# A change to a kernel

A Trainium2 kernel in raw Bass. Each change is traced through the code before it is run; then its result is given, and at the end why.

## The inputs

From the reference program:

~~~python
kernel_name = 'mk_seq_postln_d2_jaxref_r4_6f1f05'
~~~

The reference program's inputs, by name, type and shape:

~~~text
L0_attn_x: float32 [1, 2048, 512]
L0_attn_Wq: float32 [512, 512]
L0_attn_Wk: float32 [512, 512]
L0_attn_Wv: float32 [512, 512]
L0_attn_Wo: float32 [512, 512]
L0_attn_lq1: float32 [16]
L0_attn_lk1: float32 [16]
L0_attn_lq2: float32 [16]
L0_attn_lk2: float32 [16]
L0_ffn_G: float32 [512, 8]
L0_ffn_gate_w: float32 [8, 64, 512]
L0_ffn_up_w: float32 [8, 64, 512]
L0_ffn_down_w: float32 [8, 512, 64]
L0_ffn_lora_A: float32 [8, 16, 512]
L0_ffn_lora_B: float32 [8, 512, 16]
L1_attn_W_in: float32 [8512, 512]
L1_attn_conv_w: float32 [4352, 1, 4]
L1_attn_conv_b: float32 [4352]
L1_attn_dt_bias: float32 [64]
L1_attn_A_log: float32 [64]
L1_attn_D_param: float32 [64]
L1_attn_norm_w: float32 [4096]
L1_attn_W_out: float32 [512, 4096]
L1_ffn_w_gate: int8 [512, 2048]
L1_ffn_w_up: int8 [512, 2048]
L1_ffn_w_down: int8 [2048, 512]
L1_ffn_s_gate: float32 [2048]
L1_ffn_s_up: float32 [2048]
L1_ffn_s_down: float32 [512]
~~~

## The kernel

This version passes the check below. Parts that the changes do not touch are left out, as marked.

~~~python
import math
from contextlib import ExitStack
import concourse.bass as bass
from concourse import mybir
F32 = mybir.dt.float32
F32R = mybir.dt.float32r
BF16 = mybir.dt.bfloat16
ALU = mybir.AluOpType
ACT = mybir.ActivationFunctionType
AX = mybir.AxisListType
ds = bass.ds
P = 128
T = 2048
E = 512
# ... lines 15 to 19 left out
NEG = -3.0e38
# ... lines 21 to 24 left out
def constants(nc, g):
    made = g.sem("constants_made")
    with nc.Block() as block:
        @block.gpsimd
        def _(pool):
            pool.memset(g.ident[:, :], 0.0).then_inc(made, 1)
            pool.memset(g.identb[:, :], 0.0).then_inc(made, 1)
# ... lines 32 to 34 left out
            for m in (g.ident, g.identb):
                pool.affine_select(out=m[:, :], in_=m[:, :], compare_op=ALU.not_equal, fill=1.0, base=0,
                                   pattern=[[-1, P]], channel_multiplier=1).then_inc(made, 1)
            pool.affine_select(out=g.causal[:, :], in_=g.causal[:, :], compare_op=ALU.is_ge, fill=NEG, base=0,
                               pattern=[[-1, P]], channel_multiplier=1).then_inc(made, 1)
            pool.affine_select(out=g.causalT[:, :], in_=g.causalT[:, :], compare_op=ALU.is_ge, fill=NEG, base=0,
                               pattern=[[1, P]], channel_multiplier=-1).then_inc(made, 1)
# ... lines 42 to 47 left out
def qkv(nc, g, xT, Wq, Wk, Wv, QD, KD):
    with ExitStack() as ctx:
        sb = lambda name, shape, dt=F32: ctx.enter_context(nc.sbuf_tensor(name, shape, dt))
# ... lines 51 to 66 left out
        with nc.Block() as block:
# ... lines 68 to 108 left out
            def _(dve):
# ... lines 110 to 120 left out
                for n, (w, m, c) in enumerate(outs):
# ... lines 122 to 124 left out
                    dve.scalar_tensor_tensor(out=sl[:, n % NS, :], in0=ps[n % 8][:, :], scalar=(HD ** -0.5, 1.0)[w],
                                             in1=sh[:, n % NS, :].bitcast(F32), op0=ALU.mult,
# ... lines 127 to 151 left out
def attention(nc, g, QD, KD, lams):
# ... lines 153 to 169 left out
    with ExitStack() as ctx:
        sb = lambda name, shape, dt=F32: ctx.enter_context(nc.sbuf_tensor(name, shape, dt))
# ... lines 172 to 187 left out
        pb = [ctx.enter_context(nc.psum_tensor(f"prob_scores{i}", [P, 2, CHUNK], F32)) for i in range(2)]
        po = ctx.enter_context(nc.psum_tensor("times_v", [P, CHUNK], F32))
        tp = ctx.enter_context(nc.psum_tensor("turned_out", [P, 4, P], F32))
        setup, lam_in, lam, lam_sum, lam_exp = (g.sem("at_" + n) for n in ("setup", "lam_in", "lam", "lam_sum", "lam_exp"))
# ... lines 192 to 210 left out
        with nc.Block() as block:
            @block.gpsimd
            def _(pool):
                for b in range(2):
                    pool.memset(KS[b][:, :].bitcast(F32), 1.0).then_inc(setup, 1)
                for b in range(2):
                    pool.memset(VS[b][:, :, :, :], 0.0).then_inc(setup, 1)
                pool.memset(mp[:, :].bitcast(F32), 0.0).then_inc(setup, 1)
                pool.memset(part[:, :, :, :], NEG).then_inc(setup, 1)
                pool.wait_ge(setup, 6)
                for b in range(2):
                    for s in range(2):
                        pool.memset(VS[b][:, :, s, 64 * s + VD], 1.0).then_inc(setup, 1)
            @block.sync
            def _(sp):
                for n, v in enumerate(lams):
                    sp.dma_start(lv[:, n, :], v.partition_broadcast(P)).then_inc(lam_in, 16)
                sp.wait_ge(setup, 2)
# ... lines 229 to 242 left out
            def _(pe):
                def max_scores(b, base, n):
                    i, s, c = chunks[n]
                    w = min(CHUNK, (i + 1) * P - c * CHUNK)
                    pe.wait_ge(max_part, base + max(n - 1, 0))
# ... lines 248 to 250 left out
                    if c == i // 4:
                        mm = pe.matmul(pa[n % 2][:, w - P:w], g.identb[:, :], g.causal[:, :], start=False, stop=True,
# ... lines 253 to 257 left out
                def scores(p, b, u):
# ... lines 259 to 261 left out
                    for s in range(2):
# ... lines 263 to 265 left out
                        if j >= 4 * c:
                            mm = pe.matmul(pb[u % 2][:, s, 0:P], g.identb[:, :], g.causalT[:, :], start=False, stop=True,
# ... lines 268 to 291 left out
                pe.wait_ge(setup, 10)
# ... lines 293 to 338 left out
            def _(dve):
                def maxima(base, ns):
                    for n in ns:
                        i, s, c = chunks[n]
                        w = min(CHUNK, (i + 1) * P - c * CHUNK)
                        dve.wait_ge(max_scored, base + n + 1)
# ... lines 345 to 360 left out
                def combine(p, c):
# ... lines 362 to 366 left out
                    dve.tensor_scalar(r2[:, :], rL[:, :, 1], g.neg_lam[:, :], None, ALU.mult).then_inc(out_weight, 1)
                    dve.tensor_tensor(o1[:, :, :], tp[:, :, 0:VD], rL[:, :, 0].unsqueeze(2).to_broadcast([P, 4, VD]),
                                      ALU.mult).then_inc(out_weighed, 1)
                    dve.wait_ge(out_weight, n + 1)
                    dve.tensor_tensor(o2[:, :, :], tp[:, :, 64:64 + VD], r2[:, :].unsqueeze(2).to_broadcast([P, 4, VD]),
                                      ALU.mult).then_inc(out_read, 1)
# ... lines 373 to 376 left out
                for n in range(2):
                    dve.tensor_tensor(lp[:, n, :], lv[:, 2 * n, :], lv[:, 2 * n + 1, :], ALU.mult).then_inc(lam, 1)
# ... lines 379 to 386 left out
                dve.wait_ge(setup, 10)
# ... lines 388 to 424 left out
def rms_norm(nc, g, A):
    with ExitStack() as ctx:
        sb = lambda name, shape, dt=F32: ctx.enter_context(nc.sbuf_tensor(name, shape, dt))
# ... lines 428 to 431 left out
        with nc.Block() as block:
# ... lines 433 to 441 left out
            def _(dve):
# ... lines 443 to 448 left out
                dve.tensor_scalar(ms[:, :, :], ms[:, :, :], 1.0 / VD / c / c, LN_EPS / c / c, ALU.mult, ALU.add).then_inc(biased, 1)
# ... lines 450 to 452 left out
                for i in range(TT):
                    a = A[:, i, :].rearrange("p (h d) -> p h d", d=VD)
                    dve.tensor_tensor(a, a, ms[:, i, :].unsqueeze(2).to_broadcast([P, PAIRS, VD]), ALU.mult).then_inc(scaled, 1)
def turn(nc, g, X, xh, xl, mv=None, weights=None):
    tag = g.tag()
    split_after = {} if weights is None else {3 * n + 2: n for n in range(len(weights.items))}
    with ExitStack() as ctx:
# ... lines 460 to 463 left out
        with nc.Block() as block:
# ... lines 465 to 479 left out
            def _(dve):
# ... lines 481 to 486 left out
                for i in range(TT + ahead):
                    if mv is not None and i < TT:
                        dve.tensor_scalar(X[:, i, :], X[:, i, :], mv[:, i, 0:1], rstd[:, i:i + 1], ALU.subtract,
                                          ALU.mult).then_inc(normed, 1)
# ... lines 491 to 541 left out
EX = 8
# ... lines 543 to 545 left out
def moe(nc, g, X, xh, xl, W, mv):
    AR = EX * RANK + EX
    with ExitStack() as ctx:
        sb = lambda name, shape, dt=F32: ctx.enter_context(nc.sbuf_tensor(name, shape, dt))
# ... lines 550 to 557 left out
        with ExitStack() as inner:
# ... lines 559 to 561 left out
            with nc.Block() as block:
                @block.gpsimd
                def _(pool):
                    pool.memset(lower[:, :, :], 1.0).then_inc(made, 1)
                    pool.wait_ge(made, 1)
                    pool.affine_select(out=lower[:, :, :], in_=lower[:, :, :], compare_op=ALU.is_gt, fill=0.0, base=0,
                                       pattern=[[1, EX], [-1, EX]], channel_multiplier=0).then_inc(made, 1)
# ... lines 569 to 585 left out
                def _(dve):
# ... lines 587 to 590 left out
                    bc = lambda a: a.unsqueeze(2).to_broadcast([P, TT, EX])
# ... lines 592 to 599 left out
                    dve.tensor_tensor(ex[:, :, :], ex[:, :, :], bc(m[:, :]), ALU.mult).then_inc(step, 1)
                    dve.wait_ge(step, 5)
                    dve.wait_ge(made, 2)
                    si = ex[:, :, :].unsqueeze(3).to_broadcast([P, TT, EX, EX])
                    sj = ex[:, :, :].unsqueeze(2).to_broadcast([P, TT, EX, EX])
# ... lines 605 to 607 left out
                    dve.tensor_tensor(ties[:, :, :, :], ties[:, :, :, :],
                                      lower[:, :, :].unsqueeze(1).to_broadcast([P, TT, EX, EX]), ALU.mult).then_inc(step, 1)
# ... lines 610 to 614 left out
                    dve.scalar_tensor_tensor(out=w[:, :, :], in0=rank[:, :, :], scalar=1.5, in1=ex[:, :, :],
                                             op0=ALU.is_lt, op1=ALU.mult).then_inc(step, 1)
# ... lines 617 to 623 left out
        pb = lambda n, s: ctx.enter_context(nc.psum_tensor(n, s, F32))
# ... lines 625 to 629 left out
        with nc.Block() as block:
# ... lines 631 to 679 left out
            def _(dve):
                for i in range(TT + 2):
                    if i < TT:
                        dve.wait_ge(silu, i + 1)
                        dve.wait_ge(up, i + 1)
                        dve.tensor_tensor(sg[:, i % 2, :], sg[:, i % 2, :], pu[i % 2][:, :], ALU.mult).then_inc(mul, 1)
                        if i >= 2:
                            dve.wait_ge(turned, i - 1)
                        dve.tensor_tensor(lw[:, i % 2, :].rearrange("p (e r) -> p e r", r=RANK),
                                          lr[:, i, :].rearrange("p (e r) -> p e r", r=RANK),
                                          w[:, i, :].unsqueeze(2).to_broadcast([P, EX, RANK]), ALU.mult).then_inc(lweighed, 1)
                        dve.wait_ge(mul, i + 1)
                        dve.tensor_tensor(gt[:, i % 2, :].rearrange("p (e f) -> p e f", f=EF),
                                          sg[:, i % 2, :].rearrange("p (e f) -> p e f", f=EF),
                                          w[:, i, :].unsqueeze(2).to_broadcast([P, EX, EF]), ALU.mult).then_inc(gated, 1)
# ... lines 695 to 716 left out
CL = P
XO, BO, DTO = DI, 2 * DI, 2 * DI + 2 * NS
GH = 4
GROUPS = NH // GH
GC = GH * HP
GT = GC // P
HALVES = 2
HC = TT // HALVES
HT = HC * CL
KINDS = 4
def scan_inputs(nc, g, xh, xl, W, ch, dt_bias, A_log, D):
    with ExitStack() as ctx:
        sb = lambda name, shape, dt=F32: ctx.enter_context(nc.sbuf_tensor(name, shape, dt))
        raw = sb("si_raw", [P, 2, TAPS - 1 + T])
        acc = sb("si_acc", [P, 2, T])
        BT, CT = acc[:, 0, :], acc[:, 1, :]
# ... lines 733 to 739 left out
        with ExitStack() as inner:
            ps = [inner.enter_context(nc.psum_tensor(f"si_ps{b}", [P, CHUNK], F32)) for b in range(8)]
            with nc.Block() as block:
# ... lines 743 to 765 left out
                def _(act):
# ... lines 767 to 775 left out
                    for j in range(2):
                        act.activation(acc[:, j, :], acc[:, j, :], ACT.Silu).then_inc(silu, 1)
# ... lines 778 to 781 left out
                def _(dve):
# ... lines 783 to 786 left out
                    for tap in range(TAPS):
                        for j in range(2):
                            src = raw[:, j, tap:tap + T]
                            w = ch[:, DI // P + j, tap:tap + 1]
                            if tap == 0:
                                dve.tensor_scalar(acc[:, j, :], src, w, ch[:, DI // P + j, TAPS:TAPS + 1], ALU.mult,
                                                  ALU.add).then_inc(conv, 1)
                            else:
                                dve.wait_ge(conv, 2 * tap + j - 1)
                                dve.scalar_tensor_tensor(out=acc[:, j, :], in0=src, scalar=w, in1=acc[:, j, :],
                                                         op0=ALU.mult, op1=ALU.add).then_inc(conv, 1)
# ... lines 798 to 800 left out
        with nc.Block() as block:
# ... lines 802 to 806 left out
            def _(dve):
# ... lines 808 to 812 left out
                then(dve.tensor_tensor(z[:, :, :], z[:, :, :], bias[:, :].unsqueeze(1).to_broadcast([P, TT, NH]), ALU.add))
                then(dve.scalar_tensor_tensor(out=u, in0=zf, scalar=-1.0, in1=zf, op0=ALU.mult, op1=ALU.max))
# ... lines 815 to 817 left out
                then(dve.tensor_tensor(s, s, u, ALU.mult))
                then(dve.tensor_tensor(s2, s, s, ALU.mult))
                then(dve.tensor_scalar(q, s2, 1.0 / 15, None, ALU.mult))
                for k in (13, 11, 9, 7, 5, 3):
                    then(dve.scalar_tensor_tensor(out=q, in0=q, scalar=1.0 / k, in1=s2, op0=ALU.add,
                                                  op1=ALU.mult))
                then(dve.scalar_tensor_tensor(out=q, in0=q, scalar=1.0, in1=s, op0=ALU.add, op1=ALU.mult))
                then(dve.tensor_scalar(zf, zf, 0.0, None, ALU.max))
                then(dve.scalar_tensor_tensor(out=zf, in0=q, scalar=2.0, in1=zf, op0=ALU.mult, op1=ALU.add))
                then(dve.scalar_tensor_tensor(out=dA[:, :, :], in0=z[:, :, :], scalar=-1.0,
                                              in1=eA[:, :].unsqueeze(1).to_broadcast([P, TT, NH]), op0=ALU.mult, op1=ALU.mult))
        sm = sb("si_small", [P, GROUPS, HALVES, KINDS, HC, GH])
        upto, after, ones = sb("si_upto", [P, P]), sb("si_after", [P, P]), sb("si_ones", [P, P])
        made, summed, sexp, copied = g.sem("si_made"), g.sem("si_summed"), g.sem("si_sexp"), g.sem("si_copied")
        stored = g.sem("si_stored")
        with ExitStack() as inner:
            ps = [inner.enter_context(nc.psum_tensor(f"si_sum{b}", [P, HC, NH], F32)) for b in range(6)]
            with nc.Block() as block:
                @block.gpsimd
                def _(pool):
# ... lines 838 to 840 left out
                    pool.affine_select(out=upto[:, :], in_=upto[:, :], compare_op=ALU.is_ge, fill=0.0, base=0,
                                       pattern=[[1, P]], channel_multiplier=-1).then_inc(made, 1)
                    pool.affine_select(out=after[:, :], in_=after[:, :], compare_op=ALU.is_gt, fill=0.0, base=0,
                                       pattern=[[-1, P]], channel_multiplier=1).then_inc(made, 1)
# ... lines 845 to 852 left out
                def _(act):
                    for q in range(3):
                        for hf in range(HALVES):
                            act.wait_ge(summed, 2 * q + hf + 1)
                            act.activation(sm[:, :, hf, q + 1, :, :],
                                           ps[2 * q + hf][:, :, :].rearrange("p c (g h) -> p g c h", h=GH), ACT.Exp).then_inc(sexp, 1)
                @block.vector
                def _(dve):
                    for hf in range(HALVES):
                        dve.tensor_copy(sm[:, :, hf, 0, :, :],
                                        z[:, hf * HC:(hf + 1) * HC, :].rearrange("p c (g h) -> p g c h", h=GH)).then_inc(copied, 1)
# ... lines 864 to 872 left out
        Bt, CB = (raw[:, j, 0:T].rearrange("p (c n) -> p c n", n=P) for j in range(2))
        aprod, apart, apdone, acopy = g.sem("si_aprod"), g.sem("si_apart"), g.sem("si_apdone"), g.sem("si_acopy")
        bprod, bread, cprod, cread = g.sem("si_bprod"), g.sem("si_bread"), g.sem("si_cprod"), g.sem("si_cread")
        with ExitStack() as inner:
            ps = [inner.enter_context(nc.psum_tensor(f"si_at{b}", [P, 4, P], F32)) for b in range(8)]
            with nc.Block() as block:
# ... lines 879 to 908 left out
                def _(dve):
                    up = upto[:, :].unsqueeze(1).to_broadcast([P, 4, P])
                    for n in range(4):
                        sl = slice(n * CHUNK, (n + 1) * CHUNK)
                        dve.wait_ge(acopy, n + 1)
                        r = rest[:, n % 2, :]
                        dve.tensor_tensor(r, ps[n][0:NH, :, :].rearrange("p c l -> p (c l)"), a1[:, sl], ALU.subtract).then_inc(apart, 1)
                        dve.wait_ge(apart, 3 * n + 1)
                        dve.tensor_copy(a2[:, sl], r).then_inc(apart, 1)
                        dve.wait_ge(apart, 3 * n + 2)
                        dve.tensor_tensor(a3[:, sl], r, a2[:, sl], ALU.subtract).then_inc(apart, 1)
                    for n in range(4):
                        dve.wait_ge(cprod, n + 1)
                        dve.tensor_tensor(CB[:, 4 * n:4 * n + 4, :], ps[6 + n % 2][:, :, :], up, ALU.mult).then_inc(cread, 1)
                @block.sync
                def _(sp):
                    sp.wait_ge(apart, 12)
                    for n, a in enumerate((a1, a2, a3)):
                        sp.dma_start(D["sums"][n], a[:, :]).then_inc(apdone, 16)
                    sp.wait_ge(bread, 4)
                    sp.dma_start(D["B"], Bt).then_inc(apdone, 16)
                    sp.wait_ge(cread, 4)
                    sp.dma_start(D["CB"], CB).then_inc(apdone, 16)
                    sp.wait_ge(apdone, 80)
SLOTS = HC + 4
AK = 3 + 3 * GH
def scan_semaphores(g):
    names = ("x_first xin w_raw w_high w_low wo_raw wo_scaled wo_high wo_low sums_in small_in state_in state_out "
             "ip ip_read hist conv_step conv silu coef dcoef arg exped decay xt xdt xdd y_prod s_prod y_scaled y_sum "
             "s_decayed s_next yt gate_sum gated g_high g_sq g_low sq_add op op_added cleared setup acc_out").split()
    return {n: g.sem("sc_" + n) for n in names}
def scan_half(nc, g, hf, S, D, Wg, WoT, tables, hist, ssq_dram, acc_dram):
    NBK = HT // CHUNK
    CB4 = CHUNK // CL
    first = hf * GROUPS
    with ExitStack() as ctx:
        sb = lambda name, shape, dt=F32: ctx.enter_context(nc.sbuf_tensor(f"{name}_{hf}", shape, dt))
        pb = lambda name, shape: ctx.enter_context(nc.psum_tensor(f"{name}_{hf}", shape, F32))
        xh, xl = sb("sc_xh", [P, EK, HT], F32R), sb("sc_xl", [P, EK, HT], F32R)
        acc, ssq = sb("sc_acc", [P, HC, E]), sb("sc_ssq", [P, HT])
# ... lines 949 to 959 stand in the diff
        xT, zT = sb("sc_xT", [P, NBK, GT, CHUNK]), sb("sc_zT", [P, NBK, GT, CHUNK])
        M = [sb(f"sc_M{b}", [P, GH, CL]) for b in range(2)]
        xdt = [sb(f"sc_xdt{b}", [P, GH, HP]) for b in range(2)]
        xdd = [sb(f"sc_xdd{b}", [P, GH, HP]) for b in range(2)]
        ya = [sb(f"sc_y{b}", [P, GC]) for b in range(2)]
        st = [sb(f"sc_s{b}", [P, GC]) for b in range(2)]
        sd = sb("sc_sd", [P, GC])
        gx, sq = sb("sc_gx", [P, GT, 2 * CL]), sb("sc_sq", [P, GT, 2 * CL])
        gh = [sb(f"sc_gh{b}", [P, GT, 2 * CL], F32R) for b in range(2)]
        gl = [sb(f"sc_gl{b}", [P, GT, 2 * CL], F32R) for b in range(2)]
        p_ip = [pb(f"sc_pip{b}", [P, CHUNK]) for b in range(2)]
        p_arg, p_xt, p_y, p_s = pb("sc_parg", [P, GH, CL]), pb("sc_pxt", [P, GC]), pb("sc_py", [P, 2, GC]), pb("sc_ps", [P, GC])
        p_yt, p_op = pb("sc_pyt", [P, GT, 2, CL]), pb("sc_pop", [P, E])
        def wait(e, name, value):
            if not (isinstance(value, int) and value <= 0):
                e.wait_ge(S[name], value)
        q_ip = lambda G, blk, m: G * 8 + hf * 4 + blk * 4 + m
        q_cv = lambda G, blk, j: G * 4 + hf * 2 + blk * 2 + j
        q_st = lambda G, s: G * HC + s - GROUPS if hf else G * (HC - 1) + s - 1
        q_w = lambda G, m: G * 4 + hf * 4 + m
# ... lines 980 to 986 stand in the diff
                sp.dma_start(wr[:, :, :], Wg[0:1, :, :].rearrange("o (k p) n -> p (o k) n", p=P)).then_inc(S["w_raw"], 16)
                for blk in range(NBK):
                    at = slice(blk * CHUNK, (blk + 1) * CHUNK)
                    for src, dst in ((D["xT"][0], xh), (D["xT"][1], xl)):
                        sp.dma_start(dst[:, :, at].bitcast(F32), src[:, :, hf * HT + blk * CHUNK:hf * HT + (blk + 1) * CHUNK]).then_inc(
                            S["x_first" if blk == 0 else "xin"], 16)
                    if blk == 0:
                        sp.dma_start(chan[:, :, :], tables[0]).then_inc(S["x_first"], 16)
                sp.dma_start(Bt[:, :, :], D["B"][:, hf * HC:(hf + 1) * HC, :]).then_inc(S["xin"], 16)
                sp.dma_start(Ct[:, :], D["C"][:, hf * HT:(hf + 1) * HT]).then_inc(S["xin"], 16)
                sp.dma_start(CB[:, :, :], D["CB"][:, hf * HC:(hf + 1) * HC, :]).then_inc(S["xin"], 16)
                sp.dma_start(dtab[:, :, :], tables[1]).then_inc(S["xin"], 16)
                def load_w(grp):
                    sp.dma_start(wr[:, :, :], Wg[ds(grp, 1), :, :].rearrange("o (k p) n -> p (o k) n", p=P)).then_inc(S["w_raw"], 16)
                def load_wo(grp):
                    sp.dma_start(wor[:, :, :], WoT[ds(grp * GC, GC), :].rearrange("(j p) n -> p j n", p=P)).then_inc(S["wo_raw"], 16)
                def load_sums(grp):
                    for n in range(3):
                        src = D["sums"][n, ds(grp * GH, GH), hf * HT:(hf + 1) * HT]
                        sp.dma_start(arhs[n:n + 1, :, :, :], src.rearrange("h (c l) -> c h l", l=CL).unsqueeze(0)).then_inc(S["sums_in"], 16)
                        sp.dma_start(alhs[3 + GH * n:3 + GH * (n + 1), :], src).then_inc(S["sums_in"], 16)
                def load_small(grp):
                    sp.dma_start(small[:, :, :, :].rearrange("p k c h -> p (k c h)"),
                                 D["small"][:, ds((grp * HALVES + hf) * KINDS * HC * GH, KINDS * HC * GH)]).then_inc(S["small_in"], 16)
                def load_state(grp):
                    if hf == 1:
                        sp.dma_start(st[0][:, :], D["state"][ds(grp, 1), :, :].rearrange("o p n -> p (o n)")).then_inc(S["state_in"], 16)
                sp.wait_ge(S["setup"], n_setup * (hf + 1))
                load_wo(0)
                load_sums(0)
                load_small(0)
                load_state(0)
                def after_group(G, grp, last):
                    sp.wait_ge(S["w_low"], q_w(G, 4))
                    load_w(grp if last else grp + 1)
                    sp.wait_ge(S["wo_low"], (G + 1) * GT)
                    if not last:
                        load_wo(grp + 1)
                    sp.wait_ge(S["arg"], G * HC + HC)
                    if not last:
                        load_sums(grp + 1)
                    sp.wait_ge(S["s_next"], G * HC + HC)
                    sp.wait_ge(S["y_sum"], G * HC + HC)
                    sp.wait_ge(S["xdd"], G * HC + HC)
                    if not last:
                        load_small(grp + 1)
                    if hf == 0:
                        sp.dma_start(D["state"][ds(grp, 1), :, :].rearrange("o p n -> p (o n)"), st[0][:, :]).then_inc(S["state_out"], 16)
                    elif not last:
                        load_state(grp + 1)
                with sp.Fori(first, first + GROUPS - 1) as G:
                    after_group(G, G - first, False)
                after_group(first + GROUPS - 1, GROUPS - 1, True)
                if hf == 0:
                    sp.wait_ge(S["state_out"], 16 * GROUPS)
                sp.wait_ge(S["op_added"], (first + GROUPS) * HC)
                sp.dma_start(acc_dram[:, hf * HC:(hf + 1) * HC, :], acc[:, :, :]).then_inc(S["acc_out"], 16)
                sp.wait_ge(S["sq_add"], (first + GROUPS) * 8)
                sp.dma_start(ssq_dram[:, hf * HT:(hf + 1) * HT], ssq[:, :]).then_inc(S["acc_out"], 16)
                sp.wait_ge(S["acc_out"], 32 * (hf + 1))
                sp.wait_ge(S["w_raw"], 16 * (GROUPS + 1) * (hf + 1))
# ... lines 1048 to 1061 stand in the diff
                        if c < HC:
                            pool.wait_ge(S["xdt"], G * HC + c + 1)
                            pool.wait_ge(S["s_prod"], G * HC + max(c - 1, 0))
                            pool.tensor_tensor(xdd[c % 2][:, :, :], xdt[c % 2][:, :, :], bc(2, c), ALU.mult).then_inc(S["xdd"], 1)
                        if 0 <= s < HC:
                            if s == 0:
                                if hf == 0:
                                    continue
                                pool.wait_ge(S["small_in"], (G + 1) * 16)
                                pool.wait_ge(S["state_in"], (G - first + 1) * 16)
                            pool.wait_ge(S["s_next"], G * HC + s)
                            pool.tensor_tensor(heads(sd[:, :]), heads(st[s % 2][:, :]), bc(3, s), ALU.mult).then_inc(S["s_decayed"], 1)
                        if s in (1, 2):
                            j = s - 1
                            pool.wait_ge(S["wo_high"], G + 1)
                            pool.tensor_tensor(wol[:, j, :], wor[:, j, :], woh[:, j, :].bitcast(F32), ALU.subtract).then_inc(S["wo_low"], 1)
                        if s in (3, 5, 7, 9):
                            p = (s - 3) // 2
                            pool.wait_ge(S["g_sq"], G * 4 + p + 1)
                            for j in range(GT):
                                pool.wait_ge(S["sq_add"], (G * 4 + p) * 2 + j)
                                part = ssq[:, p * 2 * CL:(p + 1) * 2 * CL]
                                pool.tensor_tensor(part, part, sq[:, j, :], ALU.add).then_inc(S["sq_add"], 1)
                        if s in (4, 6, 8, 10):
                            m = s // 2 - 2
                            src = wr[:, :, m * P:(m + 1) * P]
                            pool.wait_ge(S["w_high"], q_w(G, m) + 5)
                            pool.tensor_tensor(wl[:, m, :, :], src, wh[:, m, :, :].bitcast(F32), ALU.subtract).then_inc(S["w_low"], 1)
            @block.tensor
            def _(pe):
                def ip(G, blk, m):
                    wait(pe, "w_low", q_w(G, m) + 1)
                    wait(pe, "ip_read", q_ip(G, blk, m) - 1)
                    for k in range(EK):
                        mm = product3(pe, p_ip[m % 2][:, :], (wh[:, m, k, :], wl[:, m, k, :]),
                                      (xh[:, k, blk * CHUNK:(blk + 1) * CHUNK], xl[:, k, blk * CHUNK:(blk + 1) * CHUNK]),
                                      start=(k == 0), stop=(k == EK - 1))
                    mm.then_inc(S["ip"], 1)
                pe.wait_ge(S["x_first"], 3 * 16 * (hf + 1))
                for m in range(4):
                    ip(first, 0, m)
                pe.wait_ge(S["xin"], 6 * 16 * (hf + 1))
                pe.wait_ge(S["setup"], n_setup * (hf + 1))
                with pe.Fori(first, first + GROUPS) as G:
                    for s in range(-1, SLOTS):
                        if 0 <= s < 4:
                            ip(G, 1, s)
                        c = s + 1
                        if c < HC:
# ... lines 1111 to 1118 stand in the diff
                                mm = pe.transpose(p_xt[:, j * P:(j + 1) * P], xT[:, c // CB4, j, (c % CB4) * CL:(c % CB4 + 1) * CL],
                                                  g.ident[:, :])
                            mm.then_inc(S["xt"], 1)
                        if 0 <= s < HC:
                            pe.wait_ge(S["decay"], G * HC + s + 1)
                            pe.wait_ge(S["xdt"], G * HC + s + 1)
                            pe.wait_ge(S["y_sum"], G * HC + s)
                            for h in range(GH):
                                mm = pe.matmul(p_y[:, 0, h * HP:(h + 1) * HP], M[s % 2][:, h, :], xdt[s % 2][:, h, :], start=True, stop=True)
                            if s == 0 and hf == 1:
                                pe.wait_ge(S["state_in"], (G - first + 1) * 16)
                            pe.wait_ge(S["s_next"], G * HC + s)
                            if s or hf:
                                mm = pe.matmul(p_y[:, 1, :], Ct[:, s * CL:(s + 1) * CL], st[s % 2][:, :], start=True, stop=True)
                            mm.then_inc(S["y_prod"], 1)
                            pe.wait_ge(S["xdd"], G * HC + s + 1)
                            pe.matmul(p_s[:, :], Bt[:, s, :], xdd[s % 2][:, :, :], start=True, stop=True).then_inc(S["s_prod"], 1)
                        if 1 <= s <= HC:
                            c = s - 1
                            pe.wait_ge(S["y_sum"], G * HC + c + 1)
                            if c % 2 == 0:
                                pe.wait_ge(S["gate_sum"], (G * 4 + c // 2) * 2)
                            for j in range(GT):
                                mm = pe.transpose(p_yt[:, j, c % 2, :], ya[c % 2][:, j * P:(j + 1) * P], g.ident[:, :])
                            mm.then_inc(S["yt"], 1)
                        if s >= 4:
                            c = s - 4
                            if c == 0:
                                pe.wait_ge(S["wo_low"], (G + 1) * GT)
                            pe.wait_ge(S["g_low"], G * 4 + c // 2 + 1)
                            pe.wait_ge(S["op_added"], G * HC + c)
                            b = (c // 2) % 2
                            for j in range(GT):
                                mm = product3(pe, p_op[:, :], (gh[b][:, j, (c % 2) * CL:(c % 2 + 1) * CL], gl[b][:, j, (c % 2) * CL:(c % 2 + 1) * CL]),
                                              (woh[:, j, :], wol[:, j, :]), start=(j == 0), stop=(j == GT - 1))
                            mm.then_inc(S["op"], 1)
                        if s >= HC:
                            ip(G + 1, 0, s - HC)
            @block.scalar
            def _(act):
# ... lines 1159 to 1180 left out
                with act.Fori(first, first + GROUPS) as G:
                    for s in range(-1, SLOTS):
# ... lines 1183 to 1188 left out
                        if c < HC:
                            act.wait_ge(S["arg"], G * HC + c + 1)
                            act.wait_ge(S["y_prod"], G * HC + max(c - 1, 0))
                            act.activation(M[c % 2][:, :, :], p_arg[:, :, :], ACT.Exp).then_inc(S["exped"], 1)
# ... lines 1193 to 1210 left out
                                act.activation(wor[:, j, :], wor[:, j, :], ACT.Copy, scale=dcoef[:, j, 1:2]).then_inc(S["wo_scaled"], 1)
                            act.wait_ge(S["wo_scaled"], (G + 1) * GT)
                            act.activation(woh[:, :, :], wor[:, :, :], ACT.Copy).then_inc(S["wo_high"], 1)
                        if 3 <= s < 7:
                            m = s - 3
                            act.wait_ge(S["w_raw"], (G + hf + 2) * 16)
                            act.wait_ge(S["ip"], q_ip(G, 1, m) + 1)
                            w_high(m)
            @block.vector
            def _(dve):
                def conv(G, blk, j):
                    grp = G - first
                    n = 4 * q_cv(G, blk, j)
                    dve.wait_ge(S["ip_read"], q_ip(G, blk, j) + 1)
                    if blk == 0:
                        before = hist[:, ds(grp * GT + j, 1), :].rearrange("p o k -> p (o k)")
                    else:
                        before = xr[j][0][:, CHUNK:CHUNK + TAPS - 1]
                    dve.tensor_copy(xr[j][blk][:, 0:TAPS - 1], before).then_inc(S["conv_step"], 1)
                    dve.wait_ge(S["conv_step"], n + 1)
                    if blk == NBK - 1:
                        dve.tensor_copy(hist[:, ds(grp * GT + j, 1), :].rearrange("p o k -> p (o k)"),
                                        xr[j][blk][:, CHUNK:CHUNK + TAPS - 1]).then_inc(S["hist"], 1)
                    wait(dve, "silu", q_cv(G, blk, j) - 1)
                    for tap in range(TAPS):
                        src = xr[j][blk][:, tap:tap + CHUNK]
                        w = coef[:, j, tap:tap + 1]
                        if tap == 0:
                            dve.tensor_scalar(ca[:, j, :], src, w, coef[:, j, TAPS:TAPS + 1], ALU.mult,
                                              ALU.add).then_inc(S["conv_step"], 1)
                        else:
                            dve.wait_ge(S["conv_step"], n + 1 + tap)
                            last = tap == TAPS - 1
                            dve.scalar_tensor_tensor(out=ca[:, j, :], in0=src, scalar=w, in1=ca[:, j, :], op0=ALU.mult,
                                                     op1=ALU.add).then_inc(S["conv" if last else "conv_step"], 1)
                def coefficients(G):
                    dve.tensor_copy(coef[:, :, :], chan[:, ds((G - first) * GT, GT), :]).then_inc(S["coef"], 1)
                    dve.wait_ge(S["coef"], G + hf + 1)
# ... lines 1249 to 1255 stand in the diff
                    dve.tensor_tensor(wl[:, m, :, :], wr[:, :, m * P:(m + 1) * P], wh[:, m, :, :].bitcast(F32), ALU.subtract).then_inc(S["w_low"], 1)
                dve.wait_ge(S["x_first"], 3 * 16 * (hf + 1))
                coefficients(first)
                for j in range(GT):
                    conv(first, 0, j)
                dve.wait_ge(S["xin"], 6 * 16 * (hf + 1))
                with dve.Fori(first, first + GROUPS) as G:
                    for s in range(-1, SLOTS):
                        if 5 <= s <= HC:
                            add_out(G, s - 5)
                        c = s + 1
                        if c < HC:
                            if c == 0:
                                dve.wait_ge(S["small_in"], (G + 1) * 16)
                            dve.wait_ge(S["xt"], G * HC + c + 1)
                            dve.wait_ge(S["y_prod"], G * HC + max(c - 1, 0))
# ... lines 1272 to 1279 stand in the diff
                            dve.wait_ge(S["dcoef"], G + 1)
                        if 0 <= s < HC:
                            dve.wait_ge(S["y_prod"], G * HC + s + 1)
                            dve.wait_ge(S["yt"], G * HC + max(s - 1, 0))
                            if s == 0 and hf == 0:
                                dve.tensor_copy(ya[0][:, :], p_y[:, 0, :]).then_inc(S["y_sum"], 1)
                                dve.wait_ge(S["s_prod"], G * HC + 1)
                                dve.tensor_copy(st[1][:, :], p_s[:, :]).then_inc(S["s_next"], 1)
                            else:
                                dve.tensor_tensor(heads(ya[s % 2][:, :]), heads(p_y[:, 1, :]), bc(1, s), ALU.mult).then_inc(S["y_scaled"], 1)
                                dve.wait_ge(S["y_scaled"], q_st(G, s) + 1)
                                dve.tensor_tensor(ya[s % 2][:, :], ya[s % 2][:, :], p_y[:, 0, :], ALU.add).then_inc(S["y_sum"], 1)
                                dve.wait_ge(S["s_prod"], G * HC + s + 1)
                                dve.wait_ge(S["s_decayed"], q_st(G, s) + 1)
                                if s == 1 and hf == 0:
                                    dve.wait_ge(S["state_out"], G * 16)
                                dve.tensor_tensor(st[(s + 1) % 2][:, :], sd[:, :], p_s[:, :], ALU.add).then_inc(S["s_next"], 1)
                        if s in (3, 5, 7, 9):
                            p = (s - 3) // 2
                            dve.wait_ge(S["g_high"], G * 4 + p + 1)
                            dve.tensor_tensor(gl[p % 2][:, :, :], gx[:, :, :], gh[p % 2][:, :, :].bitcast(F32), ALU.subtract).then_inc(S["g_low"], 1)
                        if s in (2, 4, 6, 8):
                            p = s // 2 - 1
                            blk, at = p // 2, (p % 2) * 2 * CL
                            dve.wait_ge(S["yt"], G * HC + 2 * p + 2)
                            dve.wait_ge(S["g_sq"], G * 4 + p)
                            dve.wait_ge(S["g_low"], G * 4 + p)
                            for j in range(GT):
                                dve.scalar_tensor_tensor(out=gx[:, j, :], in0=xT[:, blk, j, at:at + 2 * CL], scalar=dcoef[:, j, 0:1],
                                                         in1=p_yt[:, j, :, :].rearrange("p a l -> p (a l)"), op0=ALU.mult,
                                                         op1=ALU.add).then_inc(S["gate_sum"], 1)
                            dve.wait_ge(S["ip_read"], q_ip(G, blk, 3) + 1)
                            dve.wait_ge(S["gate_sum"], (G * 4 + p + 1) * 2)
                            dve.tensor_tensor(gx[:, :, :], gx[:, :, :], zT[:, blk, :, at:at + 2 * CL], ALU.mult).then_inc(S["gated"], 1)
                        if s >= HC:
                            add_out(G, s - 4)
                        if 0 <= s < GT:
# ... lines 1317 to 1321 left out
def scan_end(nc, g, X, x_dram, acc_dram, ssq_dram, mv):
    with ExitStack() as ctx:
        sb = lambda name, shape, dt=F32: ctx.enter_context(nc.sbuf_tensor(name, shape, dt))
        ssq, ones = sb("se_ssq", [P, T]), sb("se_ones", [P, 1])
        acc = sb("se_acc", [P, 4, E])
# ... lines 1327 to 1332 left out
        with nc.Block() as block:
# ... lines 1334 to 1337 left out
            def _(sp):
                sp.dma_start(ssq[:, :], ssq_dram).then_inc(ss_in, 16)
                sp.dma_start(X[:, :, :], x_dram.rearrange("(i p) n -> p i n", p=P)).then_inc(x_in, 16)
                for i in range(TT):
                    if i >= 4:
                        sp.wait_ge(added, i - 3)
                    sp.dma_start(acc[:, i % 4, :], acc_dram[:, i, :]).then_inc(a_in[i % 4], 16)
            @block.tensor
            def _(pe):
                pe.wait_ge(made, 1)
                pe.wait_ge(ss_in, 16)
                for i in range(TT):
                    mm = pe.matmul(ps[:, i:i + 1], ssq[:, i * P:(i + 1) * P], ones[:, :], start=True, stop=True)
# ... lines 1351 to 1356 left out
            def _(dve):
                dve.wait_ge(summed, 1)
                dve.tensor_scalar(rstd[:, :], ps[:, :], 1.0 / DI, LN_EPS, ALU.mult, ALU.add).then_inc(step, 1)
# ... lines 1360 to 1363 left out
                for i in range(TT):
                    dve.wait_ge(a_in[i % 4], 16 * (i // 4 + 1))
                    dve.scalar_tensor_tensor(out=X[:, i, :], in0=acc[:, i % 4, :], scalar=rstd[:, i:i + 1], in1=X[:, i, :],
                                             op0=ALU.mult, op1=ALU.add).then_inc(added, 1)
# ... lines 1368 to 1404 left out
def ffn(nc, g, X, xT_dram, weights, scales, s_down, st_all):
    with ExitStack() as ctx:
        sb = lambda name, shape, dt=F32: ctx.enter_context(nc.sbuf_tensor(name, shape, dt))
        pb = lambda name: ctx.enter_context(nc.psum_tensor(name, [P, CHUNK], F32))
# ... lines 1409 to 1422 left out
        with nc.Block() as block:
# ... lines 1424 to 1485 left out
            def _(dve):
                dve.wait_ge(vec_in, 32)
                with dve.Fori(0, ITER) as it:
                    for t in range(PER + 1):
                        if t < PER:
# ... lines 1491 to 1494 left out
                            dve.scalar_tensor_tensor(out=fz[:, t % 2, :], in0=pu[t % 2][:, :], scalar=sc[:, 1, f:f + 1],
                                                     in1=sg[:, t % 2, :], op0=ALU.mult, op1=ALU.mult).then_inc(fused, 1)
                            dve.wait_ge(high, it * PER + t + 1)
                            dve.tensor_tensor(fl[:, t % 2, :], fz[:, t % 2, :], fh[:, t % 2, :].bitcast(F32), ALU.subtract).then_inc(low, 1)
                        if t >= 1 and t % FT == 0:
                            b = t // FT - 1
                            dve.wait_ge(down, it * PER + t)
                            for i in range(4):
                                n = (it * 2 + b) * 4 + i
                                dve.wait_ge(added, n)
                                dve.tensor_tensor(tmp[:, :], pd[i][:, :], sdn[:, :], ALU.mult).then_inc(scaled, 1)
# ... lines 1506 to 1511 left out
def norm_out(nc, g, X, st_all, out):
    with ExitStack() as ctx:
# ... lines 1514 to 1517 left out
        with nc.Block() as block:
# ... lines 1519 to 1523 left out
            def _(dve):
# ... lines 1525 to 1531 left out
                for i in range(TT):
                    dve.tensor_scalar(X[:, i, :], X[:, i, :], mv[:, i, 0:1], rstd[:, i:i + 1], ALU.subtract,
                                      ALU.mult).then_inc(normed, 1)
# ... lines 1535 to 1540 left out
class Shared:
    def __init__(self, nc, ctx):
        self.nc, self.ctx, self.turns, self.sems = nc, ctx, 0, []
        self.ident = self.sbuf("ident", [P, P])
        self.identb = self.sbuf("identb", [P, P], BF16)
# ... lines 1546 to 1573 left out
def two_layers(nc, x, xT, Wq, Wk, Wv, Wo, lq1, lk1, lq2, lk2, first, gate, up, down, lora_b, scan_first, chan_table,
# ... lines 1575 to 1578 left out
    with ExitStack() as ctx:
# ... lines 1580 to 1582 left out
        D = dict(small=dram("scan_small", [P, GROUPS * HALVES * KINDS * HC * GH]), sums=dram("scan_sums", [3, NH, T], BF16),
                 B=dram("scan_B", [P, TT, NS]), C=dram("scan_C", [P, T]), CB=dram("scan_CB", [P, TT, P]),
# ... lines 1585 to 1594 left out
        with nc.sbuf_tensor("V_then_X", [P, TT, E], F32) as X:
# ... lines 1596 to 1598 left out
            with nc.sbuf_tensor("A", [P, TT, E], F32) as g.A:
                attention(nc, g, QD, KD, (lq1, lk1, lq2, lk2))
                g.end_stage()
                with ExitStack() as c:
                    ah, al = parts(nc, c, "aT", [P, EK, T])
                    raw = c.enter_context(nc.sbuf_tensor("wo_raw", [P, EK * E], F32))
# ... lines 1605 to 1608 left out
            with ExitStack() as c:
                xh, xl = parts(nc, c, "xT", [P, EK, T])
                with ExitStack() as c2:
                    raw = [c2.enter_context(nc.sbuf_tensor(f"moe_raw{b}", [P, EK * E], F32)) for b in range(2)]
# ... lines 1613 to 1620 left out
                with ExitStack() as c2:
                    raw = c2.enter_context(nc.sbuf_tensor("scan_raw", [P, EK * 2 * NS + EK * NH], F32))
# ... lines 1623 to 1639 left out
        S = scan_semaphores(g)
# ... lines 1641 to 1692 left out
~~~

## The check

Each version is built for the chip and then run in the instruction-level simulator with its race detector on. The run must end, and the outputs must be finite and agree with the reference within bounds. A version can fail by a data race, a semaphore race, a deadlock, NaN or inf, wrong values, a read of memory that it has not written, or a refusal by the build. The simulator fills memory that was never written with NaN and refuses most reads of bytes that still belong to an earlier tile.

## Change 1, to the kernel above

~~~diff
--- before.py
+++ after.py
@@ -949,11 +949,10 @@
         Bt, Ct, CB = sb("sc_B", [P, HC, NS]), sb("sc_C", [P, HT]), sb("sc_CB", [P, HC, P])
         chan, dtab = sb("sc_chan", [P, 2 * GROUPS + 2, TAPS + 1]), sb("sc_dtab", [P, 2 * GROUPS, 2])
         coef, dcoef = sb("sc_coef", [P, GT, TAPS + 1]), sb("sc_dcoef", [P, GT, 2])
-        later = sb("sc_later", [P, GH, P], BF16)
         wr, wh, wl = sb("sc_wr", [P, EK, CHUNK]), sb("sc_wh", [P, 4, EK, P], F32R), sb("sc_wl", [P, 4, EK, P], F32R)
         wor = sb("sc_wor", [P, GT, E])
         woh, wol = sb("sc_woh", [P, GT, E], F32R), sb("sc_wol", [P, GT, E], F32R)
-        arhs, alhs = sb("sc_arhs", [AK, HC, GH, CL], BF16), sb("sc_alhs", [AK, HT], BF16)
+        arhs, alhs = sb("sc_arhs", [P, HC, GH, CL], BF16), sb("sc_alhs", [P, HT], BF16)
         small = sb("sc_small", [P, KINDS, HC, GH])
         xr = [[sb(f"sc_xr{j}{b}", [P, TAPS - 1 + CHUNK]) for b in range(NBK)] for j in range(GT)]
         ca = sb("sc_ca", [P, GT, CHUNK])
@@ -980,7 +979,7 @@
         def bc(kind, c):
             return small[:, kind, c, :].unsqueeze(2).to_broadcast([P, GH, HP])
         heads = lambda a: a.rearrange("p (h d) -> p h d", d=HP)
-        n_setup = 4
+        n_setup = 3
         with nc.Block() as block:
             @block.sync
             def _(sp):
@@ -1048,14 +1047,12 @@
             @block.gpsimd
             def _(pool):
                 s0 = n_setup * hf
-                pool.wait_ge(S["cleared"], 5 * (hf + 1))
-                pool.affine_select(out=later[:, :, :], in_=later[:, :, :], compare_op=ALU.is_ge, fill=NEG, base=0,
-                                   pattern=[[0, GH], [1, CL]], channel_multiplier=-1).then_inc(S["setup"], 1)
+                pool.wait_ge(S["cleared"], 4 * (hf + 1))
                 for n in range(3):
-                    pool.affine_select(out=arhs[:, :, :, :], in_=arhs[:, :, :, :], compare_op=ALU.not_equal, fill=-1.0,
+                    pool.affine_select(out=arhs[0:AK, :, :, :], in_=arhs[0:AK, :, :, :], compare_op=ALU.not_equal, fill=-1.0,
                                        base=-3 - GH * n, pattern=[[0, HC], [-1, GH], [0, CL]],
                                        channel_multiplier=1).then_inc(S["setup"], 1)
-                    pool.wait_ge(S["setup"], s0 + 2 + n)
+                    pool.wait_ge(S["setup"], s0 + 1 + n)
                 with pool.Fori(first, first + GROUPS) as G:
                     for s in range(-1, SLOTS):
                         c = s + 1
@@ -1111,8 +1108,7 @@
                             if c == 0:
                                 pe.wait_ge(S["sums_in"], (G + 1) * 96)
                             pe.wait_ge(S["exped"], G * HC + c)
-                            pe.matmul(p_arg[:, :, :], alhs[:, c * CL:(c + 1) * CL], arhs[:, c, :, :], start=True, stop=False)
-                            pe.matmul(p_arg[:, :, :], g.identb[:, :], later[:, :, :], start=False, stop=True).then_inc(S["arg"], 1)
+                            pe.matmul(p_arg[:, :, :], alhs[:, c * CL:(c + 1) * CL], arhs[:, c, :, :], start=True, stop=True).then_inc(S["arg"], 1)
                             pe.wait_ge(S["silu"], q_cv(G, c // CB4, 1) + 1)
                             pe.wait_ge(S["xdt"], G * HC + c)
                             for j in range(GT):
@@ -1249,7 +1245,7 @@
                 def add_out(G, c):
                     dve.wait_ge(S["op"], G * HC + c + 1)
                     dve.tensor_tensor(acc[:, c, :], acc[:, c, :], p_op[:, :], ALU.add).then_inc(S["op_added"], 1)
-                for buf, value in ((arhs[:, :, :, :], 0.0), (alhs[:, :], 1.0), (later[:, :, :], 0.0), (ssq[:, :], 0.0), (acc[:, :, :], 0.0)):
+                for buf, value in ((arhs[:, :, :, :], 0.0), (alhs[:, :], 1.0), (ssq[:, :], 0.0), (acc[:, :, :], 0.0)):
                     dve.memset(buf, value).then_inc(S["cleared"], 1)
                 for m in range(4):
                     dve.wait_ge(S["w_high"], q_w(first, m) + 1)
@@ -1272,8 +1268,9 @@
                             dve.wait_ge(S["xdd"], G * HC + max(c - 1, 0))
                             dve.tensor_tensor(xdt[c % 2][:, :, :], heads(p_xt[:, :]), bc(0, c), ALU.mult).then_inc(S["xdt"], 1)
                             dve.wait_ge(S["exped"], G * HC + c + 1)
-                            dve.tensor_tensor(M[c % 2][:, :, :], M[c % 2][:, :, :],
-                                              CB[:, c, :].unsqueeze(1).to_broadcast([P, GH, CL]), ALU.mult).then_inc(S["decay"], 1)
+                            dve.scalar_tensor_tensor(out=M[c % 2][:, :, :], in0=M[c % 2][:, :, :], scalar=1.0,
+                                                     in1=CB[:, c, :].unsqueeze(1).to_broadcast([P, GH, CL]), op0=ALU.min,
+                                                     op1=ALU.mult).then_inc(S["decay"], 1)
                         if s == -1:
                             dve.wait_ge(S["wo_scaled"], G * GT)
                             dve.tensor_copy(dcoef[:, :, :], dtab[:, ds((G - first) * GT, GT), :]).then_inc(S["dcoef"], 1)
~~~

### Trace

1. The hunks in order.
 - Allocations: `later` goes. `arhs` and `alhs` grow from `AK` to `P` partitions with the same free size.
 - `n_setup` goes from 4 to 3, which touches the waits on `S["setup"]`.
 - Pool: the `cleared` wait becomes `4 * (hf + 1)`. The `affine_select` on `later` goes, the other three are cut to `arhs[0:AK]`, and the self-wait becomes `s0 + 1 + n`.
 - PE: the second matmul into `p_arg` goes, and the first takes `stop=True` and `.then_inc(S["arg"], 1)`.
 - DVE prologue: the memset list loses `later`, leaving four entries.
 - DVE loop: the product of `M` and `CB` becomes a `scalar_tensor_tensor` with `min` 1.0, then multiply.

2. Space. `later` held 4 x 128 x 2 = 1024 bytes per partition. The free bytes of `arhs` and `alhs` do not change, and a tile on fewer partitions still reserves its bytes on all 128. The total falls by 1024 bytes, so nothing here can overflow.

3. Counts on `cleared`. DVE issues four memsets per half, `arhs`, `alhs`, `ssq`, `acc`, each with +1. In half 0 Pool waits for 4, in half 1 for 8. The semaphore is shared by both halves through `S`, and 4 + 4 = 8 matches. All four must have completed, so no partial count admits Pool early. Closed by `pool.wait_ge(S["cleared"], 4 * (hf + 1))`.

4. Counts on `setup`. Half 0: s0 = 0; n = 0 raises it to 1 and waits for 1; n = 1 raises it to 2 and waits for 2; n = 2 raises it to 3 and waits for 3. Half 1: s0 = 3, with waits for 4, 5, 6. SP and PE wait for `n_setup * (hf + 1)`, which is 3 and 6. No wait asks for a fourth increment in the printed lines. The scalar prologue is left out. A use of `n_setup` there would follow the new value, and the verdict does not lean on that line.

5. Who writes rows 15 to 127 before PE reads them? AK = 3 + 3*4 = 15. `dve.memset` covers the whole of `arhs[:, :, :, :]` with 0.0 and of `alhs[:, :]` with 1.0. The DMAs write `arhs[n:n+1]` for n = 0..2 and `alhs` rows 3..14. Nothing printed writes the extra rows afterwards. Each adds 1.0 * 0.0 = 0 to the contraction. PE waits for `setup`, whose producer waited for `cleared`, so the memsets are ordered before the matmul. The extra rows are written and harmless.

6. Do the cut selects still make the same coefficients? Row p, head h is filled with -1 where p - h - 3 - 4n = 0. For n = 0 that gives rows 3..6, for n = 1 rows 7..10, for n = 2 rows 11..14. All lie in `0:AK`. Rows 0..2 stay 0 until the sums are loaded, and SP's wait for `setup` puts those loads after the selects. The result is arg[m, h, l] = sum[h, l] - sum[h, m], from three bf16 parts on each side. The operand starts at partition 0, and Pool touches SBUF only.

7. The PE change. `start=True, stop=True` makes a one-matmul group in `p_arg`, of 4 x 128 = 512 fp32 columns, one bank. The PSUM page of the Trainium skill states that the first matmul of a group overwrites its output, so no old sum remains. Before it stands `pe.wait_ge(S["exped"], G * HC + c)`. On the first trip it waits for 0; for c = 4 of the first group it waits until four exponentials have read the bank; for the last chunk c = 7 it needs seven. `arg` still rises once per chunk and is attached to the matmul, so `act.wait_ge(S["arg"], G * HC + c + 1)` keeps its meaning. The neighbours on PE are an earlier `op` or `ip` product or the transpose into `p_yt`, and the transpose into `p_xt`, which use other tensors.

8. Is the causal mask lost? The removed select kept values where l - p >= 0 and put `NEG` elsewhere, so exp gave 0 for l < m. Now exp is taken of a positive difference there. `CB` is formed earlier by `dve.tensor_tensor(CB[:, 4 * n:4 * n + 4, :], ps[6 + n % 2][:, :, :], up, ALU.mult)`. `up` is `upto`, selected with `is_ge`, `pattern=[[1, P]]`, `channel_multiplier=-1`, fill 0.0: the same triangle l - p >= 0. This CB goes to `D["CB"]` and is loaded into the half's `CB`. The masked entries are therefore zero in the second factor, and the mask survives.

9. Can inf * 0 give NaN? For l < m, arg is the negated sum of up to 127 decay terms, and it may exceed about 88, where fp32 exp overflows. `M` could then hold +inf after the activation. The new instruction takes `min` with 1.0 first: min(inf, 1) = 1, then 1 * 0 = 0. No NaN results as long as arg itself is finite, which a difference of finite sums is. The order `op0=ALU.min`, `op1=ALU.mult` closes the product.

10. Does the clamp alter wanted entries? `dA` is -1 times the softplus times `eA`, so the running sums do not rise and arg <= 0 for l >= m, up to rounding. exp is then at most about 1, and the clamp changes at most a rounding excess. On the diagonal the same three parts cancel.

11. Could an inf between ACT and DVE be refused by itself? The check states that outputs must be finite. Whether an intermediate inf is refused depends on the drawn decay sizes and on the simulator. `A_log`, `dt_bias` and the inputs are not printed. The ScalarE page says exp overflows far positive and does not promise a finite ceiling. This stays a real risk, with no line that makes it certain.

12. Legality and ordering of the DVE op. In0 and out are `M[c % 2]` at [P, 4, 128], and in1 is a step-0 broadcast of the same shape. The scalar is an immediate. Both SBUF inputs start at partition 0, hence in one quadrant, so the VectorE page's hang condition is not met. In-place access is elementwise at matching positions. The wait for `exped` stands before it, and `decay` still rises once per chunk for PE. ACT's next write to that buffer still waits for `y_prod`.

13. Weighing. Counts, ordering, space, row contents and mask all hold. The riskiest new value is the unmasked exponential in `M`, closed for the final product by `op0=ALU.min` before multiplication by the zeroed `CB`. The remaining danger is a refusal of an intermediate inf, possible and not shown. The forecast is a pass, with E as the alternative.

Verdict before the run: it passes the check (chance of passing: 68 in 100).

### Result

The version produced NaN or inf.

~~~text
NonfiniteError: dt.float32@sc_parg_0_set:[[512, 128], [1, 512]]_acted has 4259 nonfinite elements, 6.49871826171875%
~~~

## Trying a fix

Step 11 found this fault. `sc_parg_0_set` is half 0's `p_arg`, and `_acted` its `ACT.Exp` result; `[512, 128]` by `[1, 512]` is 65,536 elements, of which 4,259 are 6.4987 percent. ScalarE must cap the argument at zero before the exponential; DVE's `min` comes too late.

~~~diff
--- before.py
+++ after.py
@@ -936,5 +936,5 @@
     names = ("x_first xin w_raw w_high w_low wo_raw wo_scaled wo_high wo_low sums_in small_in state_in state_out "
              "ip ip_read hist conv_step conv silu coef dcoef arg exped decay xt xdt xdd y_prod s_prod y_scaled y_sum "
-             "s_decayed s_next yt gate_sum gated g_high g_sq g_low sq_add op op_added cleared setup acc_out").split()
+             "s_decayed s_next yt gate_sum gated g_high g_sq g_low sq_add op op_added cleared setup acc_out clamped").split()
     return {n: g.sem("sc_" + n) for n in names}
 def scan_half(nc, g, hf, S, D, Wg, WoT, tables, hist, ssq_dram, acc_dram):
@@ -1186,5 +1186,7 @@
                             act.wait_ge(S["arg"], G * HC + c + 1)
                             act.wait_ge(S["y_prod"], G * HC + max(c - 1, 0))
-                            act.activation(M[c % 2][:, :, :], p_arg[:, :, :], ACT.Exp).then_inc(S["exped"], 1)
+                            act.activation(M[c % 2][:, :, :], p_arg[:, :, :], ACT.Relu, scale=-1.0).then_inc(S["clamped"], 1)
+                            act.wait_ge(S["clamped"], G * HC + c + 1)
+                            act.activation(M[c % 2][:, :, :], M[c % 2][:, :, :], ACT.Exp, scale=-1.0).then_inc(S["exped"], 1)
                         if 0 <= s < GT:
                             ip_read(G, 1, s)
~~~

`Relu` at scale -1 gives max(-arg, 0), and `Exp` at scale -1 then gives exp(min(arg, 0)), never above about 1. `clamped` rises once per chunk, as `exped` does, and orders the two; `exped` still guards both `p_arg` and `M`. No new wait crosses engines and no buffer grows. One more semaphore and a fault in left-out lines are the remaining risks, both small. Chance of passing: 88 in 100.

The patched version passed the check.

The run confirms that capping the argument at zero before `ACT.Exp` removes the refusal, and that the counts of `clamped` hold; the patched version was not run on a chip. It cures the fault and keeps the mask matmul out. It adds one ScalarE pass and a self-wait per chunk. No run tested whether DVE's `min` is still needed. A DVE `min` on `p_arg` before the exponential was another place.

## Why change 1 failed

The deciding rule comes from the message: a nonfinite activation result is refused at the activation itself, before any later instruction can clamp it. Before the change, the matmul of `later` added `NEG` = -3.0e38 wherever l < m, so the exponential gave 0 there. That the refused elements all lie at l < m is likely; the message gives no positions.

On a chip, inf clamped to 1 and multiplied by the zero of `CB` would be harmless if `min` orders inf normally; that was not run.

The trace in hindsight. Step 11 met the real cause and left it: "Whether an intermediate inf is refused depends on the drawn decay sizes and on the simulator." Step 9 had already reached +inf in `M`, but followed only the final product, and step 13 then ranked the inf below a pass. Step 11 also quoted the check only on outputs, "The check states that outputs must be finite", and skipped that the check lists "NaN or inf" as a failure of its own.

The exact decay sizes are not printed, so the overflow was strongly suggested rather than computable. The patched version keeps the counts of steps 3 and 4 and the one-matmul group of step 7, and it passed, so the check found no second fault behind the first.

To carry over. When a mask added before an `ACT.Exp` is replaced by a clamp and a zero factor after it, bound the unmasked argument against about 88. This check refuses any nonfinite result at the activation itself, even where a later instruction would clamp it.
